# A change to a kernel

A Trainium2 kernel in Tile for eight cores. Each change is traced through the code before it is run; then its result is given, and at the end why.

## The inputs

From the reference program:

~~~python
kernel_name = 'mk_adaln_d1_jaxref_r8_0bcd7a'
~~~

The reference program's inputs, by name, type and shape, before any split over the cores:

~~~text
L0_attn_x: bfloat16 [2, 1024, 256]
L0_attn_W_qkvz: bfloat16 [12288, 256]
L0_attn_W_ba: bfloat16 [64, 256]
L0_attn_conv_w: bfloat16 [8192, 4]
L0_attn_dt_bias: bfloat16 [32]
L0_attn_A_log: bfloat16 [32]
L0_attn_norm_w: bfloat16 [128]
L0_attn_W_out: bfloat16 [256, 4096]
L0_ffn_gate_weight: bfloat16 [8, 256]
L0_ffn_gate_up_weights: bfloat16 [8, 352, 256]
L0_ffn_down_weights: bfloat16 [8, 256, 176]
L0_ffn_shared_gate_up: bfloat16 [704, 256]
L0_ffn_shared_down: bfloat16 [256, 352]
L0_c: bfloat16 [2, 256]
L0_wmod: bfloat16 [256, 1536]
~~~

## The kernel

This version passes the check below. Parts that the changes do not touch are left out, as marked.

~~~python
import math
import numpy as np
import ml_dtypes
import concourse.bass as bass
import concourse.tile as tile
from concourse import mybir
from concourse.kernels.custom_comms.mesh import (
    tile_mesh_allgather_device,
    tile_mesh_reducescatter_device,
)
F32 = mybir.dt.float32
BF = mybir.dt.bfloat16
U8 = mybir.dt.uint8
AF = mybir.ActivationFunctionType
OP = mybir.AluOpType
AX = mybir.AxisListType
ALL = ("core_a", "core_b", "hbm")
GROUPS = [list(range(8))]
def input_shard_spec():
    return {
        "L0_attn_W_qkvz": (ALL, None),
        "L0_attn_W_ba": (ALL, None),
        "L0_attn_dt_bias": (ALL,),
        "L0_attn_A_log": (ALL,),
        "L0_attn_W_out": (None, ALL),
    }
LEVELS = (2, 4, 8, 16, 32)
class PeClock:
    def __init__(self, eng):
        self.eng = eng
        self.t = 0.0
    def _add(self, k, m, n):
        c = max(n * 0.00052, 0.03)
        if k <= 64:
            c *= 0.5
        if m <= 64:
            c *= 0.5
        self.t += max(c, 0.009)
    def matmul(self, out, lhsT, rhs, **kw):
        n = 1
        for v in rhs.shape[1:]:
            n *= v
        self._add(lhsT.shape[0], lhsT.shape[1], n)
        return self.eng.matmul(out, lhsT, rhs, **kw)
    def transpose(self, out, in_, ident):
        self._add(in_.shape[0], in_.shape[1], in_.shape[0])
        return self.eng.transpose(out, in_, ident)
def _const_tables():
    p = np.arange(128)
    half = p // 64
    q = p % 64
    same = half[:, None] == half[None, :]
    ident = np.eye(128)
    ubd = same & (q[:, None] <= q[None, :])
    lbd = same & (q[:, None] > q[None, :])
    h0 = np.repeat((half == 0)[:, None], 128, 1)
    h1 = np.repeat((half == 1)[:, None], 128, 1)
    i = np.arange(64)
    neg = np.where(i[None, :] < q[:, None], -30000.0, 0.0)
    tri = (q[:, None] <= i[None, :])
    i64 = (q[:, None] == i[None, :])
    big = np.concatenate([ident, ubd, lbd, h0, h1, neg, tri, i64], axis=1).astype(ml_dtypes.bfloat16)
    masks = []
    for b in (1,) + LEVELS:
        blk = (q[:, None] // (2 * b) == i[None, :] // (2 * b))
        m = blk & ((q[:, None] // b) % 2 == 0) & ((i[None, :] // b) % 2 == 1)
        masks.append(m)
    m = np.stack(masks, axis=1).astype(np.uint8)
    flat = np.arange(1408) // 176
    sel = (flat[None, :] == np.arange(8)[:, None]).astype(ml_dtypes.bfloat16)
    return big, m.reshape(128, -1), sel
def kernel(tc: tile.TileContext, ins: dict, outs: list) -> None:
    nc = tc.nc
    V, A, G, T, SY = nc.vector, nc.scalar, nc.gpsimd, PeClock(nc.tensor), nc.sync
    x = ins["L0_attn_x"].rearrange("b s d -> (b s) d")
    wqkvz = ins["L0_attn_W_qkvz"]
    out = outs[0]
    big_np, mask_np, sel_np = _const_tables()
    big_d = nc.inline_tensor(big_np, name="cbig")
    mask_d = nc.inline_tensor(mask_np, name="cmask")
    sel_d = nc.inline_tensor(sel_np, name="csel")
    import contextlib
    es = contextlib.ExitStack()
    with es:
        cst = es.enter_context(tc.sbuf_pool(name="cst", bufs=1))
        gen = es.enter_context(tc.psum_pool(name="gen", bufs=2))
        tps = es.enter_context(tc.psum_pool(name="tps", bufs=1))
        rps = es.enter_context(tc.psum_pool(name="rps", bufs=1))
        gtp = es.enter_context(tc.sbuf_pool(name="gtp", bufs=1))
        sp = es.enter_context(tc.sbuf_pool(name="sp", bufs=2))
        kqp = es.enter_context(tc.sbuf_pool(name="kqp", bufs=3))
        stp = es.enter_context(tc.sbuf_pool(name="stp", bufs=2))
        tp1 = es.enter_context(tc.sbuf_pool(name="tp1", bufs=1))
        eap = contextlib.ExitStack()
        ap_ = eap.enter_context(tc.sbuf_pool(name="ap", bufs=1))
        esu = contextlib.ExitStack()
        su = esu.enter_context(tc.sbuf_pool(name="su", bufs=1))
        def gps(shape, dtype=F32):
            return gen.tile(shape, dtype, tag="p", name="p")
        def tb_(i, shape, dtype=F32):
            return tps.tile(shape, dtype, tag=f"t{i}", name=f"t{i}")
        trot = [0]
        def gpt(shape, dtype=F32):
            trot[0] = (trot[0] + 1) % 3
            return tb_(trot[0], shape, dtype)
        pid = SY.partition_id()
        A.preload_act_table_set("natural_log_exp_and_others")
        big = cst.tile([128, 832], BF, name="big")
        SY.dma_start(out=big[:, 0:128], in_=big_d[:, 0:128])
        ident = big[:, 0:128]
        ubd = big[:, 128:256]
        lbd = big[:, 256:384]
        h01 = [big[:, 384:512], big[:, 512:640]]
        negm = big[:, 640:704]
        tri = big[:, 704:768]
        i64 = big[:, 768:832]
        xin = su.tile([128, 16, 256], BF, name="xin")
        wq = su.tile([128, 12, 256], BF, name="wq")
        wmod = su.tile([128, 2, 1536], BF, name="wmod")
        def ld_x(s):
            for b in range(2):
                i = b * 8 + 2 * s
                SY.dma_start(out=xin[:, i:i + 2, :], in_=x[i * 128:(i + 2) * 128, :].rearrange("(t p) d -> p t d", p=128))
        def ld_mod(j):
            A.dma_start(out=wmod[:, :, j * 512:(j + 1) * 512], in_=ins["L0_wmod"][:, j * 512:(j + 1) * 512].rearrange("(k p) o -> p k o", p=128))
        csb = cst.tile([2, 256], BF, name="csb")
        G.dma_start(out=csb[:], in_=ins["L0_c"][:, :])
        ld_x(0)
        ld_mod(0)
        for k in range(2):
            A.dma_start(out=wq[:, 6 * k:6 * k + 6, :], in_=wqkvz[k * 768:(k + 1) * 768, :].rearrange("(t p) d -> p t d", p=128))
        SY.dma_start(out=big[:, 128:832], in_=big_d[:, 128:832])
        cw = cst.tile([128, 2, 4, 4], BF, name="cw")
        cwd = ins["L0_attn_conv_w"]
        SY.dma_start(out=cw[:, :, 0, :], in_=cwd[bass.ds(pid * 256, 256), :].rearrange("(k p) t -> p k t", p=128))
        SY.dma_start(out=cw[:, :, 1, :], in_=cwd[bass.ds(pid * 256 + 2048, 256), :].rearrange("(k p) t -> p k t", p=128))
        for k in range(2):
            SY.dma_start(out=cw[:, k, 2:4, :], in_=cwd[bass.ds(pid * 512 + 4096 + k * 256, 256), :].rearrange("(r p) t -> p r t", p=128))
        masks = cst.tile([128, 6, 64], U8, name="masks")
        G.dma_start(out=masks[:], in_=mask_d[:].rearrange("p (l i) -> p l i", l=6))
        wba = cst.tile([8, 256], BF, name="wba")
        G.dma_start(out=wba[:], in_=ins["L0_attn_W_ba"][:, :])
        dtb = cst.tile([128, 4], BF, name="dtb")
        alog = cst.tile([128, 4], BF, name="alog")
        G.dma_start(out=dtb[:], in_=ins["L0_attn_dt_bias"][:].partition_broadcast(128))
        G.dma_start(out=alog[:], in_=ins["L0_attn_A_log"][:].partition_broadcast(128))
        normw = cst.tile([128, 1], BF, name="normw")
        G.dma_start(out=normw[:], in_=ins["L0_attn_norm_w"][:].unsqueeze(1))
        wo = cst.tile([128, 2, 512], BF, name="wo")
        G.dma_start(out=wo[:], in_=ins["L0_attn_W_out"][:, :].rearrange("(k p) f -> p k f", p=128))
        for s in range(1, 4):
            ld_x(s)
        for j in (1, 2):
            ld_mod(j)
        ET = mybir.EngineType
        eman = contextlib.ExitStack()
        eman.enter_context(tc.manual_schedule(engines={ET.PE, ET.Activation, ET.DVE, ET.Pool}))
        eps5 = cst.tile([128, 1], F32, name="eps5")
        V.memset(eps5[:], 1e-5)
        epsk = cst.tile([128, 1], F32, name="epsk")
        V.memset(epsk[:], 1.28e-4)
        zero1 = cst.tile([128, 1], F32, name="zero1")
        V.memset(zero1[:], 0.0)
        one1 = cst.tile([128, 1], F32, name="one1")
        V.memset(one1[:], 1.0)
        half = cst.tile([128, 1], F32, name="half")
        V.memset(half[:], 0.5)
        mhalf = cst.tile([128, 1], F32, name="mhalf")
        V.memset(mhalf[:], -0.5)
        ones32 = cst.tile([128, 128], F32, name="ones32")
        V.memset(ones32[:], 1.0)
        ebase = cst.tile([128, 1], F32, name="ebase")
        V.memset(ebase[:], math.e)
        onesb = cst.tile([128, 1], BF, name="onesb")
        V.memset(onesb[:], 1.0)
        onesm = cst.tile([128, 128], F32, name="onesm")
        V.memset(onesm[:], 1.0 / 256.0)
        T1b = [cst.tile([128, 8, 2, 128], BF, name=f"T1b{i}") for i in range(2)]
        ATb = [cst.tile([128, 8, 2, 128], BF, name=f"ATb{i}") for i in range(2)]
        c32 = cst.tile([128, 2, 2], F32, name="c32")
        scf = cst.tile([128, 2, 2], F32, name="scf")
        sc = cst.tile([128, 2, 3, 2], BF, name="sc")
        def SC1():
            cps0 = gpt([128, 2, 2], BF)
            for kt in range(2):
                T.transpose(cps0[:, kt], csb[:, kt * 128:(kt + 1) * 128], big[0:2, 0:2])
            V.tensor_copy(c32[:], cps0[:])
            A.activation(scf[:], c32[:], AF.Exp, scale=-1.0)
        def SC2():
            V.tensor_scalar(scf[:], scf[:], 1.0, None, OP.add)
            V.reciprocal(scf[:], scf[:])
            V.tensor_tensor(out=scf[:], in0=scf[:], in1=c32[:], op=OP.mult)
            for j in range(3):
                V.tensor_copy(sc[:, :, j, :], scf[:])
                if j < 2:
                    V.tensor_tensor(out=scf[:], in0=scf[:], in1=sc[:, :, j, :], op=OP.subtract)
        mod = cst.tile([128, 6, 2, 2], F32, name="mod")
        modv = mod[:].rearrange("p a k b -> p (a k) b")
        def MODgen(j3):
            mps = gps([128, 4, 3, 2])
            for j in range(4):
                for kt in range(2):
                    T.matmul(mps[:, j].rearrange("p a b -> p (a b)"), wmod[:, kt, j3 * 512 + j * 128:j3 * 512 + (j + 1) * 128], sc[:, kt].rearrange("p a b -> p (a b)"), start=(kt == 0), stop=(kt == 1))
            mv3 = modv[:, j3 * 4:(j3 + 1) * 4]
            V.tensor_copy(mv3, mps[:, :, 2, :])
            V.tensor_tensor(out=mv3, in0=mv3, in1=mps[:, :, 1, :], op=OP.add)
            V.tensor_tensor(out=mv3, in0=mv3, in1=mps[:, :, 0, :], op=OP.add)
            for j in (1, 4):
                if j // 2 == j3:
                    V.tensor_scalar(mod[:, j], mod[:, j], 1.0, None, OP.add)
            for j in (2, 5):
                if j // 2 != j3:
                    continue
                mneg = cst.tile([128, 2, 2], F32, name=f"mneg{j}")
                V.tensor_scalar(mneg[:], mod[:, j], -1.0, None, OP.mult)
                V.tensor_tensor(out=mneg[:], in0=mneg[:], in1=mod[:, j], op=OP.max)
                V.tensor_scalar(mneg[:], mneg[:], 0.25, None, OP.max)
                msgn = cst.tile([128, 2, 2], F32, name=f"msgn{j}")
                V.tensor_scalar(msgn[:], mod[:, j], 0.0, 2.0, OP.is_ge, OP.mult)
                V.tensor_scalar(msgn[:], msgn[:], -1.0, None, OP.add)
                V.tensor_tensor(out=mod[:, j], in0=mneg[:], in1=msgn[:], op=OP.mult)
            yield
        WT = ap_.tile([128, 2, 1536], BF, name="WT")
        def WTR(g):
            for kt in range(2):
                ps = gps([128, 768], BF)
                for t in range(6):
                    T.transpose(ps[:, t * 128:(t + 1) * 128], wq[:, g * 6 + t, kt * 128:(kt + 1) * 128], ident)
                A.copy(WT[:, kt, g * 768:(g + 1) * 768], ps[:])
        diag = ap_.tile([128, 8, 4, 128], BF, name="diag")
        cw32 = cst.tile([128, 8, 4], F32, name="cw32")
        nexpA = cst.tile([128, 4], F32, name="nexpA")
        dtb32 = cst.tile([128, 4], F32, name="dtb32")
        WbaT = cst.tile([128, 2, 8], BF, name="WbaT")
        def SMALL():
            V.tensor_copy(cw32[:], cw[:].rearrange("p k c t -> p (k c) t"))
            V.tensor_copy(dtb32[:], dtb[:])
            A.activation(nexpA[:], alog[:], AF.Exp)
            V.tensor_scalar(nexpA[:], nexpA[:], -1.0, None, OP.mult)
            ps = gpt([128, 2, 8], BF)
            for kt in range(2):
                T.transpose(ps[:, kt, :], wba[:, kt * 128:(kt + 1) * 128], big[0:8, 0:8])
            V.tensor_copy(WbaT[:], ps[:])
        st6 = cst.tile([128, 16, 6], F32, name="st6")
        mv = cst.tile([128, 4, 4, 2], F32, name="mv")
        rstd = cst.tile([128, 4, 4], F32, name="rstd")
        hT = ap_.tile([128, 2, 16, 2, 64], BF, name="hT")
        xnp = esu.enter_context(tc.sbuf_pool(name="xnp", bufs=2))
        def STATS(s, js):
            for j in js:
                i = (j // 2) * 8 + 2 * s + j % 2
                V.bn_stats(st6[:, i, :], xin[:, i, :])
                V.bn_aggr(mv[:, s, j, :], st6[:, i, :])
        def RSTD(s):
            V.tensor_scalar(rstd[:, s], mv[:, s, :, 1], 1e-5, None, OP.add)
            G.tensor_tensor(out=rstd[:, s], in0=rstd[:, s], in1=mhalf[:].broadcast_to([128, 4]), op=OP.pow)
        def LNgen(s):
            xn = xnp.tile([128, 4, 256], BF, name="xn")
            for b in range(2):
                for k in range(2):
                    i = b * 8 + 2 * s + k
                    j = b * 2 + k
                    V.tensor_scalar(xn[:, j, :], xin[:, i, :], mv[:, s, j, 0:1], rstd[:, s, j:j + 1], OP.subtract, OP.mult)
            for kt in range(2):
                ps = gps([128, 2, 256], BF)
                for b in range(2):
                    for k in range(2):
                        T.transpose(ps[:, b, k * 128:(k + 1) * 128], xn[:, b * 2 + k, kt * 128:(kt + 1) * 128], ident)
                for b in range(2):
                    if b:
                        V.tensor_scalar(hT[:, kt, 4 * s:4 * s + 4, b, :], ps[:, b, :].rearrange("p (c t) -> p c t", c=4), mod[:, 1, kt, b:b + 1], mod[:, 0, kt, b:b + 1], OP.mult, OP.add)
                    else:
                        A.activation(hT[:, kt, 4 * s:4 * s + 4, b, :], ps[:, b, :].rearrange("p (c t) -> p c t", c=4), AF.Identity, bias=mod[:, 0, kt, b:b + 1], scale=mod[:, 1, kt, b:b + 1])
                yield
        beta = cst.tile([128, 32, 2], F32, name="beta")
        ghl = cst.tile([128, 2, 64], BF, name="ghl")
        ec = cst.tile([128, 4, 64], F32, name="ec")
        negeg = cst.tile([128, 64], F32, name="negeg")
        E = [cst.tile([128, 16, 64], BF, name=f"E{s}") for s in range(4)]
        def G1gen(s0, s1):
            n = 4 * (s1 - s0)
            us = slice(16 * s0, 16 * s1)
            bap = gps([128, n, 8])
            for c in range(n):
                for kt in range(2):
                    T.matmul(bap[:, c, :], hT[:, kt, 4 * s0 + c].rearrange("p b t -> p (b t)"), WbaT[:, kt, :], start=(kt == 0), stop=(kt == 1))
            ba = gtp.tile([128, n, 2, 2, 2], F32, name=f"ba{s0}")
            V.tensor_copy(ba[:].rearrange("p c k t r -> p c (k t r)"), bap[:])
            bq = ba[:, :, :, 0, :].rearrange("p c k r -> p (c k) r")
            bb = beta[:, 8 * s0:8 * s1, :]
            A.activation(bb, bq, AF.Exp, scale=-1.0)
            V.tensor_scalar(bb, bb, 1.0, None, OP.add)
            V.reciprocal(bb, bb)
            ax = gtp.tile([128, n, 4], F32, name=f"ax{s0}")
            V.tensor_tensor(out=ax[:].rearrange("p c (k r) -> p c k r", k=2), in0=ba[:, :, :, 1, :], in1=dtb32[:].rearrange("p (k r) -> p k r", k=2).unsqueeze(1).broadcast_to([128, n, 2, 2]), op=OP.add)
            an = gtp.tile([128, n, 4], F32, name=f"an{s0}")
            V.tensor_scalar(an[:], ax[:], -1.0, None, OP.mult)
            V.tensor_tensor(out=an[:], in0=an[:], in1=ax[:], op=OP.min)
            A.activation(an[:], an[:], AF.Exp)
            A.activation(an[:], an[:], AF.Ln, bias=one1[:])
            V.tensor_scalar(ax[:], ax[:], 0.0, None, OP.max)
            V.tensor_tensor(out=an[:], in0=an[:], in1=ax[:], op=OP.add)
            V.tensor_tensor(out=an[:], in0=an[:], in1=nexpA[:].unsqueeze(1).broadcast_to([128, n, 4]), op=OP.mult)
            gg = an[:].rearrange("p c f -> p (c f)")
            V.tensor_copy(ghl[:, 0, us], gg)
            V.tensor_tensor(out=ghl[:, 1, us], in0=gg, in1=ghl[:, 0, us], op=OP.subtract)
            yield
        def G2gen(s0, s1):
# ... lines 309 to 311 left out
            def mk_rh(s):
                rh = rhs[s] = gtp.tile([128, 16, 64], BF, name=f"rh{s % 2}")
                (V if s == 0 else G).tensor_tensor(out=rh[:], in0=tri.unsqueeze(1).broadcast_to([128, 16, 64]), in1=ghl[:, 0, 16 * s:16 * s + 16].unsqueeze(2).broadcast_to([128, 16, 64]), op=OP.mult)
# ... lines 315 to 332 left out
        nwn = cst.tile([128, 1], F32, name="nwn")
        WoT = cst.tile([128, 4, 256], BF, name="WoT")
        def DIAG(e, cs):
            for c in cs:
                for t in range(4):
                    e.tensor_scalar(diag[:, c, t, :], ident, cw32[:, c, t:t + 1], None, OP.mult)
        def WOgen():
            V.tensor_scalar(nwn[:], normw[:], -1.0, None, OP.mult)
            ps = gps([128, 4, 256], BF)
            for hd in range(4):
                for dt in range(2):
                    T.transpose(ps[:, hd, dt * 128:(dt + 1) * 128], wo[:, dt, hd * 128:(hd + 1) * 128], ident)
            V.tensor_scalar(WoT[:], ps[:], nwn[:], None, OP.mult)
            yield
        yT = cst.tile([128, 2, 4, 64], BF, name="yT")
        HALO = [cst.tile([128, 8, 2, 3], BF, name=f"halo{i}") for i in range(3)]
        XB, KQ, VT, ZS, KD, WTD, EPS2, PART = ({} for _ in range(8))
        XS = [None]
        done = {"W": set(), "C": set(), "T": set(), "D": set(), "CONV": set(), "V": set(), "Z": set()}
        def PROJgen(s):
            Xb = XB[s] = [tp1.tile([128, 2, 259], BF, name=f"Xb{c}") for c in range(8)]
# ... lines 354 to 366 left out
        def CONVgen(s):
            Xb = XB[s]
            kq = KQ[s] = [kqp.tile([128, 4, 2, 2, 64], BF, name=f"kq{k}") for k in range(2)]
            for k in range(2):
                for ty in (1, 0):
                    c = k * 4 + ty
                    ps = gps([128, 2, 256])
                    for t in range(4):
                        T.matmul(ps[:], diag[:, c, t, :], Xb[c][:, :, t:t + 256], start=(t == 0), stop=(t == 3))
                    A.activation(kq[k][:, :, 1 - ty], ps[:].rearrange("p b (c t) -> p c b t", c=4), AF.Silu)
                    if (k, ty) == (1, 0):
                        done["CONV"].add(s)
                    yield
        def Vgen(s):
            Xb = XB[s]
            while s >= 2 and s - 2 not in done["C"]:
                yield "wait"
            vt = VT[s] = sp.tile([128, 8, 2, 128], BF, name="vt")
            for c4 in range(4):
                ps = gps([128, 2, 2, 128])
                for k in range(2):
                    for r in range(2):
                        c = k * 4 + 2 + r
                        for t in range(4):
                            for b in range(2):
                                o0 = c4 * 64 + t
                                T.matmul(ps[b * 64:(b + 1) * 64, k, r, :], Xb[c][:, b, o0:o0 + 64], diag[:, c, t, :], start=(t == 0), stop=(t == 3))
                A.activation(vt[:, 2 * c4:2 * c4 + 2], ps[:], AF.Silu)
                yield
            done["V"].add(s)
        def Zgen(s):
            while s >= 2 and s - 2 not in done["D"]:
                yield "wait"
            zs = ZS[s] = sp.tile([128, 16, 128], BF, name="zs")
            for c4 in range(4):
                ps = gps([128, 2, 256])
                for k in range(2):
                    wcol = k * 768 + 512
                    for kt in range(2):
                        T.matmul(ps[:, k, :], hT[:, kt, 4 * s + c4].rearrange("p b t -> p (b t)"), WT[:, kt, wcol:wcol + 256], start=(kt == 0), stop=(kt == 1))
                A.activation(zs[:, 4 * c4:4 * c4 + 4].rearrange("p u d -> p (u d)"), ps[:].rearrange("p k f -> p (k f)"), AF.Silu)
                yield
            done["Z"].add(s)
        def second(ap, b):
            return ap.rearrange("p u (n t) -> p u n t", t=2 * b)[:, :, :, b:]
        def Tgen(s):
            kq = KQ[s]
            us = slice(16 * s, 16 * s + 16)
            sq = [tp1.tile([128, 4, 2, 2, 64], BF, name=f"sq{k}") for k in range(2)]
            for k in range(2):
                V.tensor_tensor(out=sq[k][:], in0=kq[k][:], in1=kq[k][:], op=OP.mult)
            X = tp1.tile([128, 8, 2, 64], BF, name="X")
# ... lines 419 to 427 left out
            KQs = tp1.tile([128, 8, 64], BF, name="KQs")
# ... lines 429 to 435 left out
            ss = tp1.tile([128, 8, 2], F32, name="ss")
            V.tensor_scalar(ss[:], ssp[:], 1.28e-4, None, OP.add)
            rk2 = tp1.tile([128, 8], F32, name="rk2")
            V.reciprocal(rk2[:], ss[:, :, 0])
            dinv = tp1.tile([128, 8], F32, name="dinv")
            G.tensor_tensor(out=dinv[:], in0=ss[:, :, 0], in1=half[:].broadcast_to([128, 8]), op=OP.pow)
            Xj = tp1.tile([128, 8, 2], F32, name="Xj")
            V.tensor_tensor(out=Xj[:], in0=beta[:, 8 * s:8 * s + 8, :], in1=rk2[:].unsqueeze(2).broadcast_to([128, 8, 2]), op=OP.mult)
            Xn = tp1.tile([128, 16], BF, name="Xn")
            V.tensor_scalar(Xn[:], Xj[:].rearrange("p q r -> p (q r)"), -1.0, None, OP.mult)
            E2 = tp1.tile([128, 8, 2, 64], BF, name="E2")
            V.tensor_tensor(out=E2[:].rearrange("p q r i -> p (q r) i"), in0=E[s][:], in1=Xn[:].unsqueeze(2).broadcast_to([128, 16, 64]), op=OP.mult)
            P = tp1.tile([128, 8, 2, 64], BF, name="P")
# ... lines 449 to 451 left out
            PT = tp1.tile([128, 8, 2, 64], BF, name="PT")
# ... lines 453 to 463 left out
            kT = sp.tile([128, 8, 128], BF, name="kT")
# ... lines 465 to 469 left out
            AT = ATb[s % 2]
            kd = KD[s] = sp.tile([128, 8, 2, 128], BF, name="kd")
            kdsc = tp1.tile([128, 8, 2], F32, name="kdsc")
            eps2 = EPS2[s] = sp.tile([128, 8], F32, name="eps2")
            for li, b2 in enumerate(LEVELS):
                nb = 64 // (2 * b2)
                XT = tp1.tile([128, 8, 2, 64], BF, name="XT")
                Vs = tp1.tile([128, 8, 2, 32], BF, name="Vs")
# ... lines 478 to 503 left out
                    V.tensor_scalar(eps2[:], ss[:, :, 1], 1.28e-4, None, OP.mult)
                elif li < 3:
                    b = li - 1
                    hb = slice(b * 64, (b + 1) * 64)
                    V.tensor_tensor(out=AT[hb, :, :, b * 64:(b + 1) * 64], in0=KQs[hb].unsqueeze(2).broadcast_to([64, 8, 2, 64]), in1=E2[hb], op=OP.mult)
                elif li == 3:
                    G.tensor_tensor(out=kd[:, :, 1, :], in0=kT[:], in1=kdsc[:, :, 1:2].broadcast_to([128, 8, 128]), op=OP.mult)
                    V.tensor_tensor(out=kd[:, :, 0, :], in0=kT[:], in1=kdsc[:, :, 0:1].broadcast_to([128, 8, 128]), op=OP.mult)
                yield
            T1 = T1b[s % 2]
            for b in range(2):
                hb = slice(b * 64, (b + 1) * 64)
                (V if b else G).tensor_tensor(out=T1[hb, :, :, b * 64:(b + 1) * 64], in0=X[hb], in1=dinv[hb].unsqueeze(2).unsqueeze(3).broadcast_to([64, 8, 2, 64]), op=OP.mult)
            XE = sp.tile([128, 8, 2, 64], BF, name="XE")
            V.tensor_tensor(out=XE[:].rearrange("p q r i -> p (q r) i"), in0=X[:].rearrange("p q r i -> p (q r) i"), in1=negeg[:, us].unsqueeze(2).broadcast_to([128, 16, 64]), op=OP.mult)
            done["T"].add(s)
            XS[0] = (Wgen(s, kT, XE), T.t + 2.5)
            yield 0.0
        def Wgen(s, kT, XE):
            Wt = WTD[s] = sp.tile([128, 8, 2, 2, 64], BF, name="Wt")
            for hf in range(2):
                wp_ = [gps([128, 4, 2, 64]) for b in range(2)]
                for qq in range(4):
                    q = 4 * hf + qq
                    for b in range(2):
                        hb = slice(b * 64, (b + 1) * 64)
                        T.matmul(wp_[b][:, qq].rearrange("p r i -> p (r i)"), kT[hb, q, :], XE[hb, q].rearrange("p r i -> p (r i)"), start=True, stop=True)
                A.copy(Wt[:, 4 * hf:4 * hf + 4, 0], wp_[0][:])
                V.tensor_copy(Wt[:, 4 * hf:4 * hf + 4, 1], wp_[1][:])
                yield 1.0
            done["W"].add(s)
        SST = [None]
        def Cgen(s):
            kq, vt, kd, Wt, T1, AT = KQ[s], VT[s], KD[s], WTD[s], T1b[s % 2], ATb[s % 2]
            PART[s] = sp.tile([128, 2, 4, 2, 64], BF, name="part")
            for c4 in range(4):
                first = s == 0 and c4 == 0
                S = SST[0]
                Sn = stp.tile([128, 2, 2, 2, 128], BF, name="S")
                u = 16 * s + 4 * c4
                uo = rps.tile([128, 2, 2, 128], F32, name="UO")
                for k in range(2):
                    q = c4 * 2 + k
                    for r in range(2):
                        T.matmul(uo[:, k, r, :], T1[:, q, r, :], vt[:, q, r, :], start=(k == 0 and r == 0), stop=(first and k == 1 and r == 1))
                if not first:
                    rp = rps.tile([128, 2, 2, 128], F32, name="R0")
                    for k in range(2):
                        for b in range(2):
                            T.matmul(rp[b * 64:(b + 1) * 64, k], kq[k][:, c4, 1, b, :], S[:, b, k], start=True, stop=True)
                    Rs = tp1.tile([128, 4, 128], BF, name="Rs")
                    V.tensor_tensor(out=Rs[:], in0=rp[:].rearrange("p k r d -> p (k r) d"), in1=negeg[:, u:u + 4].unsqueeze(2).broadcast_to([128, 4, 128]), op=OP.mult)
                    for k in range(2):
                        for r in range(2):
                            for b in range(2):
                                T.matmul(uo[b * 64:(b + 1) * 64, k, r, :], Wt[:, c4 * 2 + k, b, r, :], S[:, b, k, r, :], start=False, stop=(k == 1 and r == 1))
                Us = tp1.tile([128, 2, 2, 128], BF, name="Us")
                A.copy(Us[:], uo[:])
                SG = []
                if not first:
                    for b in range(2):
                        Sg = tp1.tile([128, 4, 128], BF, name=f"Sg{b}")
                        G.tensor_tensor(out=Sg[:], in0=S[:, b].rearrange("p k r d -> p (k r) d"), in1=ec[:, 2 + b, u:u + 4].unsqueeze(2).broadcast_to([128, 4, 128]), op=OP.mult)
                        SG.append(Sg)
                yield
                sb = [rps.tile([128, 2, 2, 128], F32, name=f"R{1 - b}") for b in range(2)]
                for k in range(2):
                    q = c4 * 2 + k
                    for r in range(2):
                        for b in range(2):
                            hb = slice(b * 64, (b + 1) * 64)
                            T.matmul(sb[b][:, k, r, :], kd[hb, q, r, :], Us[hb, k, r, :], start=True, stop=True)
                for b in range(2):
                    so = Sn[:, b].rearrange("p k r d -> p (k r) d")
                    si = sb[b][:].rearrange("p k r d -> p (k r) d")
                    if first:
                        V.tensor_copy(so, si)
                    else:
                        V.tensor_tensor(out=so, in0=si, in1=SG[b][:], op=OP.add)
                for k in range(2):
                    q = c4 * 2 + k
                    for r in range(2):
                        T.matmul(uo[:, k, r, :], AT[:, q, r, :], Us[:, k, r, :], start=True, stop=first)
                        if not first:
                            T.matmul(uo[:, k, r, :], ident, Rs[:, 2 * k + r, :], start=False, stop=True)
                O = stp.tile([128, 4, 128], BF, name="O", bufs=3)
                A.copy(O[:].rearrange("p (k r) d -> p k r d", k=2), uo[:])
                SST[0] = Sn
                if c4 == 3:
                    done["C"].add(s)
                Ds.append(Dgen(s, c4, O))
                yield
        Ds = []
        def Dgen(s, c4, O):
            while s not in done["Z"]:
                yield
            zs, eps2, part = ZS[s], EPS2[s], PART[s]
            sqj = stp.tile([128, 128], BF, name="sqj")
            ms = stp.tile([128, 2, 2], F32, name="ms")
            mf = ms[:].rearrange("p q r -> p (q r)")
            for j in range(4):
                A.activation(sqj[:], O[:, j, :], AF.Square, accum_out=mf[:, j:j + 1])
            yield
            V.scalar_tensor_tensor(ms[:], ms[:], 1.0 / 128.0, eps2[:, 2 * c4:2 * c4 + 2].unsqueeze(2).broadcast_to([128, 2, 2]), OP.mult, OP.add)
            G.tensor_tensor(out=mf, in0=mf, in1=mhalf[:].broadcast_to([128, 4]), op=OP.pow)
            yield
            yield
            og = stp.tile([128, 4, 128], BF, name="og")
            for j in range(4):
                V.scalar_tensor_tensor(og[:, j, :], O[:, j, :], mf[:, j:j + 1], zs[:, 4 * c4 + j, :], OP.mult, OP.mult)
            yield
            oT = stp.tile([128, 4, 128], BF, name="oT")
            ps = gps([128, 4, 128], BF)
            for hd in range(4):
                T.transpose(ps[:, hd, :], og[:, hd, :], ident)
            A.copy(oT[:], ps[:])
            yield
            ps = gps([128, 2, 2, 64])
            for dt in range(2):
                for hd in range(4):
                    T.matmul(ps[:, dt].rearrange("p b t -> p (b t)"), WoT[:, hd, dt * 128:(dt + 1) * 128], oT[:, hd, :], start=(hd == 0), stop=(hd == 3))
            V.tensor_tensor(out=part[:, :, c4], in0=ps[:], in1=mod[:, 2].unsqueeze(3).broadcast_to([128, 2, 2, 64]), op=OP.mult)
            if c4 == 3:
                tile_mesh_reducescatter_device(tc, yT[:, :, s, :], part[:].rearrange("p d c b t -> p d (c b t)"), "R p t (S c) -> S p t c", replica_groups=GROUPS, op=OP.add)
                done["D"].add(s)
            yield
        W = {}
        def Fgen():
            gu = ins["L0_ffn_gate_up_weights"]
            gw = pools["wp"].tile([8, 256], BF, name="gw")
            G.dma_start(out=gw[:], in_=ins["L0_ffn_gate_weight"][:, :])
            sel = pools["wp"].tile([8, 11, 128], BF, name="sel")
            G.dma_start(out=sel[:], in_=sel_d[:].rearrange("e (t p) -> e t p", t=11))
            xm = pools["wp"].tile([128, 2, 256], BF, name="xm")
            xr = x.rearrange("(m t) d -> t m d", t=64)
            for s in range(4):
                SY.dma_start(out=xm[(s % 2) * 64:(s % 2) * 64 + 64, s // 2, :], in_=xr[:, bass.ds((pid % 2) * 16 + pid // 2 + 4 * s, 1), :].rearrange("t m d -> t (m d)"))
            fl = pools["wp"].tile([128, 1], F32, name="fl")
            flag_d = nc.inline_tensor(np.repeat((np.arange(8) % 2 == 1).astype(np.float32)[:, None], 128, 1), name="cflag")
            SY.dma_start(out=fl[:], in_=flag_d[bass.ds(pid, 1), :].rearrange("o p -> p o"))
            FT = pools["wp"].tile([128, 2, 2, 1792], BF, name="FT")
            DT = pools["wp"].tile([128, 14, 256], BF, name="DT")
            G.memset(FT[:, :, :, 1760:1792], 0.0)
            G.memset(DT[96:128, 13, :], 0.0)
            sgu = ins["L0_ffn_shared_gate_up"]
            for t in range(14):
                rw = pools["rawp"].tile([128, 2, 256], BF, name="rw")
                n = 96 if t == 13 else 128
                for h in range(2):
                    if t >= 11:
                        SY.dma_start(out=rw[0:n, h, :], in_=sgu[h * 352 + (t - 11) * 128:h * 352 + (t - 11) * 128 + n, :])
                        continue
                    f0 = t * 128
                    while f0 < (t + 1) * 128:
                        e = f0 // 176
                        f1 = min((t + 1) * 128, (e + 1) * 176)
                        r0 = h * 176 + f0 - e * 176
                        SY.dma_start(out=rw[f0 - t * 128:f1 - t * 128, h, :], in_=gu[e, r0:r0 + f1 - f0, :])
                        f0 = f1
                ps = gps([128, 2, 2, 128], BF)
                for kt in range(2):
                    for h in range(2):
                        T.transpose(ps[:, kt, h, 0:n], rw[0:n, h, kt * 128:(kt + 1) * 128], big[0:n, 0:n])
                A.copy(FT[:, :, :, t * 128:t * 128 + n], ps[:, :, :, 0:n])
                yield
            dwr = pools["wp"].tile([128, 2, 1760], BF, name="dwr", tag="big")
            dw = ins["L0_ffn_down_weights"]
            for dt in range(2):
                SY.dma_start(out=dwr[:, dt, 0:1408].rearrange("p (e f) -> p e f", e=8), in_=dw[:, dt * 128:(dt + 1) * 128, :].rearrange("e p f -> p e f"))
                SY.dma_start(out=dwr[:, dt, 1408:1760], in_=ins["L0_ffn_shared_down"][dt * 128:(dt + 1) * 128, :])
            for g0 in range(0, 14, 4):
                g1 = min(14, g0 + 4)
                ps = gps([128, 4, 256], BF)
                for t in range(g0, g1):
                    n = 96 if t == 13 else 128
                    for dt in range(2):
                        T.transpose(ps[0:n, t - g0, dt * 128:(dt + 1) * 128], dwr[:, dt, t * 128:t * 128 + n], ident)
                nfull = min(g1, 13) - g0
                if nfull:
                    A.copy(DT[:, g0:g0 + nfull, :], ps[:, 0:nfull, :])
                if g1 == 14:
                    A.copy(DT[0:96, 13, :], ps[0:96, 13 - g0, :])
                yield
            gwT = pools["wp"].tile([128, 2, 8], F32, name="gwT")
            ps = gps([128, 2, 8], BF)
            for kt in range(2):
                T.transpose(ps[:, kt, :], gw[:, kt * 128:(kt + 1) * 128], big[0:8, 0:8])
            V.tensor_copy(gwT[:], ps[:])
            xmT = pools["wp"].tile([128, 2, 256], BF, name="xmT")
            xps = gps([128, 2, 256], BF)
            for dt in range(2):
                for k in range(2):
                    T.transpose(xps[:, dt, k * 128:(k + 1) * 128], xm[:, k, dt * 128:(dt + 1) * 128], ident)
            A.copy(xmT[:], xps[:])
            modb = pools["wp"].tile([128, 3, 2], F32, name="modb")
            V.tensor_tensor(out=modb[:], in0=mod[:, 3:6, :, 1], in1=mod[:, 3:6, :, 0], op=OP.subtract)
            V.scalar_tensor_tensor(modb[:], modb[:], fl[:], mod[:, 3:6, :, 0], OP.mult, OP.add)
            W.update(FT=FT, DT=DT, gwT=gwT, xmT=xmT, modb=modb, sel=sel)
        def FFN(s0, s1, gp_, bp_, yp_):
# ... lines 703 to 707 left out
            def ft(shape, dtype, name):
                return pools["fp"].tile(shape, dtype, name=name + sx)
# ... lines 710 to 745 left out
            CB, DL = [], []
# ... lines 747 to 777 left out
            act = pools["wp"].tile([128, 14, n], BF, name="act" + sx, tag="big" if n > 64 else "act1")
            ng = 512 // (2 * n)
            groups = [(a, min(a + ng, 11)) for a in range(0, 11, ng)] + [(a, min(a + ng, 14)) for a in range(11, 14, ng)]
            for t0, t1 in groups:
# ... lines 782 to 787 left out
                sg = pools["fpp"].tile([128, ng, n], BF, name="sg" + sx)
                A.activation(sg[:, 0:k], gp[:, 0:k, 0, :], AF.Silu)
                if t0 < 11:
# ... lines 791 to 793 left out
                    sg2 = pools["fpp"].tile([128, ng, n], BF, name="sg2" + sx)
# ... lines 795 to 802 left out
                    T.matmul(yp[:, dt], DT[:, t, dt * 128:(dt + 1) * 128], act[:, t, :], start=(t == 0), stop=(t == 13))
                V.scalar_tensor_tensor(y2[:, dt], yp[:, dt], modb[:, 2, dt:dt + 1], x2[:, dt], OP.mult, OP.add)
            yield
            rows = min(n, 128)
            fin = ft([rows, nt, 256], BF, "fin")
            if n % 128 and nt > 1:
                G.memset(fin[n % 128:128, nt - 1, :], 0.0)
            fps = bp_([rows, nt, 256], BF)
            for tt, (o, m) in enumerate(tiles):
                for dt in range(2):
                    T.transpose(fps[0:m, tt, dt * 128:(dt + 1) * 128], y2[:, dt, o:o + m], ident)
                V.tensor_copy(fin[0:m, tt], fps[0:m, tt])
            allf = pools["wp"].tile([rows, 8, nt * 256], BF, name="allf" + sx, tag="big" if n > 64 else "allf1")
            tile_mesh_allgather_device(tc, allf[:], fin[:].rearrange("p k d -> p (k d)"), "R p f -> S p R f", replica_groups=GROUPS)
            for s in range(s0, s1):
                j = s - s0
                h = (j % 2) * 64
                for b in range(2):
                    SY.dma_start(out=out[b, s * 256:(s + 1) * 256, :].rearrange("(c t) d -> t c d", c=4),
                                 in_=allf[h:h + 64].rearrange("p (c b) f -> p b c f", b=2)[:, b, :, (j // 2) * 256:(j // 2) * 256 + 256])
        def run(g):
            for _ in g:
                pass
        def adv(g):
            try:
                return next(g)
            except StopIteration:
                return "done"
        fz = cst.tile([128, 512], BF, name="fz")
        V.memset(fz[:], 0.0)
        def fill(n):
            fp_ = rps.tile([128, 512], F32, name="R1")
            for _ in range(n):
                T.matmul(fp_[:], fz[:, 0:128], fz[:], start=True, stop=True)
        fill(12)
        SC1()
        fill(6)
        SC2()
        for j in range(4):
            STATS(0, (j,))
        RSTD(0)
        WTR(0)
        fill(4)
        run(MODgen(0))
        fill(3)
        SMALL()
        run(LNgen(0))
        DIAG(V, (1, 0, 5, 4))
        WTR(1)
        fill(3)
        run(G1gen(0, 1))
        pg = PROJgen(0)
        for _ in range(4):
            adv(pg)
            fill(1)
        fill(4)
        run(G2gen(0, 1))
        fill(3)
        STATS(1, range(4))
        RSTD(1)
        run(CONVgen(0))
        for s in range(2, 4):
            STATS(s, range(4))
            RSTD(s)
        DIAG(V, (2, 3, 6, 7))
        for tl in (ATb[0], T1b[0], ATb[1], T1b[1]):
            G.memset(tl[:], 0.0)
        eman.close()
        def plan():
            yield from pg
            yield from LNgen(1)
            yield from Vgen(0)
            for s in range(2, 4):
                yield from LNgen(s)
            yield from G1gen(1, 4)
            p1 = PROJgen(1)
            g2 = G2gen(1, 4)
            for i in range(5):
                next(p1)
                yield
            next(g2)
            yield
            yield from p1
            yield from g2
            yield from CONVgen(1)
            yield from Zgen(0)
            yield from MODgen(1)
            yield from MODgen(2)
            yield from WOgen()
            esu.close()
            yield from Vgen(1)
            yield from Zgen(1)
            for s in range(2, 4):
                yield from PROJgen(s)
                yield from CONVgen(s)
                yield from Vgen(s)
                yield from Zgen(s)
            eap.close()
            pools["wp"] = es.enter_context(tc.sbuf_pool(name="wp", bufs=1, reuse_waits="tile"))
            pools["rawp"] = es.enter_context(tc.sbuf_pool(name="rawp", bufs=3, reuse_waits="tile"))
            pools["fp"] = es.enter_context(tc.sbuf_pool(name="fp", bufs=1, reuse_waits="tile"))
            pools["fpp"] = es.enter_context(tc.sbuf_pool(name="fpp", bufs=2, reuse_waits="tile"))
            yield from Fgen()
        pools = {}
        with tc.manual_schedule(engines={ET.PE, ET.Activation, ET.DVE}):
            DEF = {"T": 1.3, "C": 1.5, "D": 1.2, "X": 1.2, "P": 0.4, "W": 1.0}
            cur = {"T": None, "C": None, "W": None, "X": None, "P": [plan(), T.t]}
            nxt = {"T": 0, "C": 0}
            pend = []
            X1 = None
            alt = 0
            while len(done["D"]) < 4 or pend or Ds:
                for g in Ds:
                    pend.append([g, T.t + 1.2])
                Ds.clear()
                if XS[0] is not None:
                    cur["W"] = list(XS[0])
                    XS[0] = None
                if cur["T"] is None and nxt["T"] < 4 and nxt["T"] in done["CONV"] and (nxt["T"] < 2 or nxt["T"] - 2 in done["C"]):
                    cur["T"] = [Tgen(nxt["T"]), T.t + 0.5]
                    nxt["T"] += 1
                if cur["C"] is None and nxt["C"] < 4 and nxt["C"] in done["W"] and nxt["C"] in done["V"]:
                    cur["C"] = [Cgen(nxt["C"]), T.t + 0.6]
                    nxt["C"] += 1
                if cur["X"] is None and X1 is None and 2 in done["D"] and nxt["T"] > 3 and cur["T"] is None and "modb" in W:
                    X1 = FFN(0, 3, gpt, gpt, gpt)
                    cur["X"] = [X1, T.t + 6.0]
                order = [("T", cur["T"]), ("W", cur["W"]), ("C", cur["C"])]
                rest = [("D", d) for d in pend[:3]]
                if alt % 2:
                    order += [("P", cur["P"])] + rest + [("X", cur["X"])]
                else:
                    order += rest + [("X", cur["X"]), ("P", cur["P"])]
                order = [(k, e) for k, e in order if e is not None]
                pick = next(((k, e) for k, e in order if e[1] <= T.t), None)
                if pick is None:
                    pick = min(order, key=lambda ke: ke[1][1])
                    T.t = max(T.t, pick[1][1])
                k, e = pick
                if k in "DXP":
                    alt += 1
                r = adv(e[0])
                if r == "done":
                    if k == "D":
                        pend.remove(e)
                    else:
                        cur[k] = None
                else:
                    e[1] = T.t + (r if isinstance(r, float) else DEF[k])
            pl = cur["P"][0] if cur["P"] is not None else iter(())
            run(pl)
            if X1 is None:
                X1 = FFN(0, 3, gpt, gpt, gpt)
            run(X1)
        run(FFN(3, 4, gpt, gpt, gpt))
~~~

## The check

Each version is built for the chip and then run in the instruction-level simulator with its race detector on. The run must end, and the outputs must be finite and agree with the reference within bounds. A version can fail by a data race, a semaphore race, a deadlock, NaN or inf, wrong values, a read of memory that it has not written, or a refusal by the build. The simulator fills memory that was never written with NaN and refuses most reads of bytes that still belong to an earlier tile. Tile gives a tile its slot at its first write; tiles of one tag take their slots in the order in which the code first writes them, while other ready work may be reordered; a deadlock over slots is found when the kernel is built. The race detector takes semaphore waits and drains, with what follows from them, as order. Queue order serves between TensorE's matmuls and transposes, except in the row-tile case below; on another engine it does not order a compute instruction's write after an earlier compute instruction's read, whatever the distance. It also counts as data races, when nothing orders them, two engines on one PSUM bank and 32-partition quadrant, reads included; two matmuls from different row tiles of one tiling mode into one bank and quadrant; and two Pool instructions in which different Q7 cores both read or both write the same 16 partitions, the cores being counted from each operand's start partition. A wait on an engine's compute instruction covers its earlier compute instructions. Most reads of SBUF or PSUM bytes last written under another tensor's name are refused, padding included.

## Change 1, to the kernel above

~~~diff
--- before.py
+++ after.py
@@ -29,12 +29,17 @@
     def __init__(self, eng):
         self.eng = eng
         self.t = 0.0
+        self.mode = None
     def _add(self, k, m, n):
         c = max(n * 0.00052, 0.03)
         if k <= 64:
             c *= 0.5
         if m <= 64:
             c *= 0.5
+        mode = (k <= 64, m <= 64)
+        if mode != self.mode:
+            c += 0.11
+        self.mode = mode
         self.t += max(c, 0.009)
     def matmul(self, out, lhsT, rhs, **kw):
         n = 1
@@ -205,6 +210,7 @@
             V.tensor_copy(mv3, mps[:, :, 2, :])
             V.tensor_tensor(out=mv3, in0=mv3, in1=mps[:, :, 1, :], op=OP.add)
             V.tensor_tensor(out=mv3, in0=mv3, in1=mps[:, :, 0, :], op=OP.add)
+            yield 0.5
             for j in (1, 4):
                 if j // 2 == j3:
                     V.tensor_scalar(mod[:, j], mod[:, j], 1.0, None, OP.add)
@@ -214,9 +220,11 @@
                 mneg = cst.tile([128, 2, 2], F32, name=f"mneg{j}")
                 V.tensor_scalar(mneg[:], mod[:, j], -1.0, None, OP.mult)
                 V.tensor_tensor(out=mneg[:], in0=mneg[:], in1=mod[:, j], op=OP.max)
+                yield 0.5
                 V.tensor_scalar(mneg[:], mneg[:], 0.25, None, OP.max)
                 msgn = cst.tile([128, 2, 2], F32, name=f"msgn{j}")
                 V.tensor_scalar(msgn[:], mod[:, j], 0.0, 2.0, OP.is_ge, OP.mult)
+                yield 0.5
                 V.tensor_scalar(msgn[:], msgn[:], -1.0, None, OP.add)
                 V.tensor_tensor(out=mod[:, j], in0=mneg[:], in1=msgn[:], op=OP.mult)
             yield
@@ -586,7 +594,7 @@
                         T.matmul(uo[:, k, r, :], AT[:, q, r, :], Us[:, k, r, :], start=True, stop=first)
                         if not first:
                             T.matmul(uo[:, k, r, :], ident, Rs[:, 2 * k + r, :], start=False, stop=True)
-                O = stp.tile([128, 4, 128], BF, name="O", bufs=3)
+                O = stp.tile([128, 4, 128], BF, name="O", bufs=6)
                 A.copy(O[:].rearrange("p (k r) d -> p k r d", k=2), uo[:])
                 SST[0] = Sn
                 if c4 == 3:
@@ -598,8 +606,8 @@
             while s not in done["Z"]:
                 yield
             zs, eps2, part = ZS[s], EPS2[s], PART[s]
-            sqj = stp.tile([128, 128], BF, name="sqj")
-            ms = stp.tile([128, 2, 2], F32, name="ms")
+            sqj = stp.tile([128, 128], BF, name="sqj", bufs=1)
+            ms = stp.tile([128, 2, 2], F32, name="ms", bufs=6)
             mf = ms[:].rearrange("p q r -> p (q r)")
             for j in range(4):
                 A.activation(sqj[:], O[:, j, :], AF.Square, accum_out=mf[:, j:j + 1])
@@ -608,11 +616,11 @@
             G.tensor_tensor(out=mf, in0=mf, in1=mhalf[:].broadcast_to([128, 4]), op=OP.pow)
             yield
             yield
-            og = stp.tile([128, 4, 128], BF, name="og")
+            og = stp.tile([128, 4, 128], BF, name="og", bufs=3)
             for j in range(4):
                 V.scalar_tensor_tensor(og[:, j, :], O[:, j, :], mf[:, j:j + 1], zs[:, 4 * c4 + j, :], OP.mult, OP.mult)
             yield
-            oT = stp.tile([128, 4, 128], BF, name="oT")
+            oT = stp.tile([128, 4, 128], BF, name="oT", bufs=3)
             ps = gps([128, 4, 128], BF)
             for hd in range(4):
                 T.transpose(ps[:, hd, :], og[:, hd, :], ident)
@@ -885,10 +893,10 @@
             yield from p1
             yield from g2
             yield from CONVgen(1)
-            yield from Zgen(0)
             yield from MODgen(1)
             yield from MODgen(2)
             yield from WOgen()
+            yield from Zgen(0)
             esu.close()
             yield from Vgen(1)
             yield from Zgen(1)
~~~

### Trace

1. The hunks, in order.
 - `PeClock`: a `mode` field adds 0.11 to the estimated clock when `(k <= 64, m <= 64)` changes. It touches no memory, but it shifts every pick of the scheduling loop.
 - `MODgen`: three `yield 0.5` lines inside the DVE chain over `mod`, `mneg`, `msgn`.
 - `Cgen`: tag `O` of `stp` goes from 3 to 6 slots.
 - `Dgen`: `sqj` goes from 2 slots to 1, `ms` from 2 to 6, `og` and `oT` from 2 to 3.
 - `plan`: `Zgen(0)` moves behind `MODgen(1)`, `MODgen(2)`, `WOgen()`, still before `esu.close()`.

2. Clock. On the first call `self.mode` is None, so 0.11 is added; later calls compare two tuples. `_add` returns nothing and feeds only `T.t`. The emitted matmuls keep their operands. Only interleaving changes, so every constraint that must hold on any interleaving has to be checked below.

3. `MODgen` yields. `run(MODgen(0))` ignores yielded values, so the emission there is the same. In `plan`, 0.5 is a float and `r if isinstance(r, float) else DEF[k]` takes it. Does a PSUM tile stay open across the new yield? The last reader of `mps` is `in1=mps[:, :, 0, :]`, directly before the first yield, so the `p` slot is already fully consumed in emission order. For j3=1 the chain runs j=2 only: `mneg2`, `msgn2`, then `mod[:, 2]`. For j3=2 it runs j=4 and j=5. The tiles have their own names in `cst`, so foreign DVE work placed between the pieces cannot overwrite them.

4. Can someone read a half-finished `mod[:, 2]`? The reader is `in1=mod[:, 2].unsqueeze(3)` at the end of `Dgen`. `Dgen` starts with `while s not in done["Z"]: yield`. `done["Z"].add(0)` is now reached only after both `MODgen` calls and `WOgen` have been exhausted. So `mod[:, 2]` and `WoT` are emitted before any `Dgen` body. The new order makes this structural. `modb` reads `mod[:, 3:6]` in `Fgen`, later in `plan` than both.

5. Moving `Zgen(0)`: its operands are `hT` and `WT`, both in `ap_`, closed only by `eap.close()`. `esu.close()` frees `xin`, `wq`, `wmod`, `xnp`, none of which Zgen reads, and `MODgen(2)`, the last printed `wmod` reader, remains ahead of it. `zs` for s=0 is written by ACT before `og` reads it, because of the `done["Z"]` test.

6. Does the delay of Z(0) starve an `O` slot? ACT, PE and DVE are emitted in program order, so a `A.copy(O...)` that waits for a slot whose readers come later on ACT would be a cycle, and readers that come later on DVE can close one too. C(0) needs only W(0) and V(0), both possible before Z(0). It emits four `O` tiles: c4=0..3 fill slots 0 to 3 of 6. All four copies pass with no D body emitted. C(1) needs `nxt["C"] in done["V"]`, and `Vgen(1)` stands after `Zgen(0)` in `plan`. So no fifth `O` exists while Z(0) is missing.

7. The next trips. O5 and O6 (s=1, c4=0 and 1) take slots 4 and 5. O7 (c4=2) needs one of the six slots freed, most likely D(0,0)'s, so its `og` step should be emitted earlier. After Z(0), D(0,0) needs one advance for the squares, one for `ms`, one empty, one for `og`, spaced 1.2. Before O7, `plan` runs four Vgen(1) steps of 32 matmuls at about 0.033, roughly 1 each, then C(1) starts at least 0.6 later and needs six advances spaced 1.5. That is over 10 units of clock. T(2) waits for CONV(2), which `plan` places after Z(1), and C(1) waits for W(1), so T(1) and W(1) outrank D before C(1) does. `alt` hands every second D/X/P pick to D first, and D(0,0) is first in `pend`. Four advances at 1.2 fit with a wide margin.

8. O8 needs a second slot freed, most likely D(0,1)'s, in `pend[:3]` alongside D(0,0), and it comes about 3 units after O7. O9 belongs to C(2), which needs V(2), W(2) and all of PROJ(2), CONV(2) first; by then D(0,2) has long passed. D(0,3) enters the first three once D(0,0) is removed. The Z(2) wait on `done["D"]` holds back `plan`, not D, so D(0) can still finish. This margin rests on clock estimates rather than a guard, so some risk stays.

9. `sqj` with one slot: it is written four times per D by ACT and nobody reads it. A new tile waits only for earlier ACT writes, which precede it on the same queue; Tile issues the required wait. No cycle follows.

10. `ms`, `og`, `oT`: at most three D generators advance at a time. `ms` is first written at the squares and last read at `og`; three open tiles fit in six slots. Each starting D takes the next slot; a finished generator leaves `pend` only after its final step, so no more than three `ms` are open in emission order. `og` is written at one step and read by the transposes at the next; three slots cover three generators. `oT` likewise. Could a later D overtake an earlier one and reach a slot whose reader is unemitted? With three active and three slots, the fourth generator is outside `pend[:3]` until one of the three has finished, and it can take the slot that this one leaves. When the middle one finishes first, the fourth enters while the oldest may lag, but list order gives the oldest the pick whenever it is ready.

11. `part` has two slots in `sp`, first written in the last D step. `part` for s=2 needs the s=0 reduce-scatter, emitted with D(0,3); D(2,·) waits on Z(2), which waits for `done["D"]` to hold 0. Closed by `while s >= 2 and s - 2 not in done["D"]`.

12. `gen` tag `p` with two slots: Wgen opens two and consumes both before its yield; Dgen, Zgen, Vgen, LNgen consume theirs before yielding. Reordered picks cannot leave a tile open. The PROJgen and Tgen bodies are partly left out. PSUM tags are not altered, so the bank layout is as before.

13. Can the slower-looking clock make W be overwritten through `XS[0]`? W(s) is ready 2.5 after T(s) and needs three advances. Within its levels T(s+1) spaces its advances by 1.3 after each, leaving gaps for W over at least five levels. It finishes in time.

14. Space: `O` +3072, `og` +1024, `oT` +1024, `sqj` -256, `ms` about +128 bytes, so about 4992 per partition. The visible sum is about 38.5K `cst`, 5K `gtp`, 45K `sp`, 12K `kqp`, 17K `stp`, 29K `tp1`, 22.5K `ap`, 24.6K `su` and `xnp`, near 194K bytes. The Trainium skill's SBUF page gives about 208 KiB usable, 212,992 bytes. Hidden tiles in the FFN pools prevent an exact total, but the visible gap is some 19K.

15. Weighing. No new operand, no new unordered access, no uninitialized read. The riskiest place is the `O` ring while Z(0) is late; it is closed for s=0 by six slots against four tiles together with `nxt["C"] in done["V"]`, and for s=1 by the D pacing. A slot deadlock is the leading residual risk, then space. The forecast is a pass.

Verdict before the run: it passes the check (chance of passing: 83 in 100).

### Result

The version passed the check.

## Why change 1 passed

A near version read memory that it had not written, or went out of bounds:

~~~text
concourse.bass_interp.WorkerFailure: Worker process crashed during simulation: 1 (exit code 1), 2 (exit code 1), 3 (exit code 1), 4 (exit code 1), 5 (exit code 1), 6 (exit code 1), 7 (exit code 1), 8 (exit code 1)
Worker 1 raised RuntimeError: Attempt to read data for sbuf tensor WoT_220 (id: 55) accessed memory that's uninitialized
(The other workers' errors are in this exception's `raised`, and on stderr.)
~~~

From that version to this one:

~~~diff
--- before.py
+++ after.py
@@ -894,8 +894,8 @@
             yield from g2
             yield from CONVgen(1)
-            yield from Zgen(0)
             yield from MODgen(1)
             yield from MODgen(2)
             yield from WOgen()
+            yield from Zgen(0)
             esu.close()
             yield from Vgen(1)
~~~

The easiest break is in the sixth advance of `Dgen`, not counting those spent waiting for Z, where the matmuls read `WoT[:, hd, dt * 128:(dt + 1) * 128]`. The deciding rule comes from the code. `Dgen` tests only `while s not in done["Z"]`, and no test asks whether `WOgen` has been emitted. The order in `plan` must supply that: `yield from WOgen()` now stands before `yield from Zgen(0)`, so `done["Z"].add(0)` cannot come before the writes of `WoT` and of `mod[:, 2]`.

The near version has `Zgen(0)` ahead of `MODgen(1)`. Its message names `WoT_220` as "uninitialized", and `Dgen` is the only reader printed. A read emitted ahead of its writer has nothing to depend on, so Tile adds no wait. The earlier passing kernel had that order too, and only pacing protected it. Counted from the advance that completes Z(0), `WOgen` came in the third advance of `plan`. With four yields in each of `MODgen(1)` and `MODgen(2)` it comes in the ninth. That these yields tipped the race is likely; a version without them but with the other hunks was not run.

The `O`, `ms`, `og` and `oT` rings held in the run, with the `O` ring resting on clock pacing beyond its first six tiles.

On a chip. No chip run of this version is shown, and a pass in the simulator leaves that open.

The trace in hindsight. Step 4 decided it: it names `WoT`, `mod[:, 2]` and the `done["Z"]` test, and calls the new order structural. It did not say that the old order with the new yields would fail. Recounted and right: 4992 added bytes, 32 matmuls per `Vgen(1)` step at about 0.033, O7 in the sixth advance of C(1), four advances of D up to `og`. Step 15 put the `O` ring first as the risk, while the near run broke at `WoT`, which step 4 had closed. Steps 7, 8 and 13 rest on clock estimates, and step 14 on a total with hidden tiles; the pass settles those doubts for this schedule.

To carry over. When yields are added to generators that a clock interleaves, check for each consumer whether a flag or the emission order, and not pacing, puts every producer of its operands (here `WoT` and `mod[:, 2]`) before it.
